# A change to a kernel

A Trainium2 kernel in raw Bass. Each change is traced through the code before it is run; then its result is given, and at the end why.

## The inputs

The reference program's inputs, by name, type and shape:

~~~text
dense_ctx: float32 [2048, 16]
ids: int32 [2048, 39]
tbl_0: float32 [1250, 16]
tbl_1: float32 [1250, 16]
tbl_2: float32 [125000, 16]
tbl_3: float32 [125000, 16]
tbl_4: float32 [12500, 16]
tbl_5: float32 [125000, 16]
tbl_6: float32 [125000, 16]
tbl_7: float32 [125000, 16]
tbl_8: float32 [1250, 16]
tbl_9: float32 [12500, 16]
tbl_10: float32 [12500, 16]
tbl_11: float32 [12500, 16]
tbl_12: float32 [12500, 16]
tbl_13: float32 [12500, 16]
tbl_14: float32 [1000, 16]
tbl_15: float32 [1000, 16]
tbl_16: float32 [125000, 16]
tbl_17: float32 [12500, 16]
tbl_18: float32 [1000, 16]
tbl_19: float32 [1000, 16]
tbl_20: float32 [1250, 16]
tbl_21: float32 [12500, 16]
tbl_22: float32 [1250, 16]
tbl_23: float32 [12500, 16]
tbl_24: float32 [12500, 16]
tbl_25: float32 [1250, 16]
tbl_26: float32 [125000, 16]
tbl_27: float32 [125000, 16]
tbl_28: float32 [1250, 16]
tbl_29: float32 [1250, 16]
tbl_30: float32 [12500, 16]
tbl_31: float32 [12500, 16]
tbl_32: float32 [12500, 16]
tbl_33: float32 [125000, 16]
tbl_34: float32 [125000, 16]
tbl_35: float32 [1250, 16]
tbl_36: float32 [125000, 16]
tbl_37: float32 [1250, 16]
tbl_38: float32 [1250, 16]
W_top1: float32 [272, 512]
b_top1: float32 [512]
W_top2: float32 [512, 256]
b_top2: float32 [256]
W_top3: float32 [256, 1]
L0_rec_w0: float32 [39, 39, 128]
L0_rec_w1: float32 [39, 64, 128]
L0_rec_w2: float32 [39, 64, 128]
L0_rec_b0: float32 [128]
L0_rec_b1: float32 [128]
L0_rec_b2: float32 [128]
~~~

## The kernel

This version passes the check below. Lines that stand in the diff are not repeated here, as marked.

~~~python
import concourse.bass as bass
from concourse import mybir
from contextlib import ExitStack
F32 = mybir.dt.float32
F32R = mybir.dt.float32r
I32 = mybir.dt.int32
ALU = mybir.AluOpType
ACT = mybir.ActivationFunctionType
BATCH, NF, D, S, K1 = 2048, 39, 16, 128, 64
DENSE, H1, H2 = 16, 512, 256
TB = 128
TILES = BATCH // TB
DC = 4
CPT = D // DC
N = DC * TB
R2 = 2 * NF
NO = 3
R0 = NO * NF
T0 = 7
LAST0 = 2 * NF
T1 = 20
# ... lines 22 to 33 stand in the diff
SPL = sorted(SPLIT)
PLAIN = [k for k in range(STEPS) if k not in SPLIT]
NS, NS_PRE = len(SPL), sum(L1B <= k < L2 for k in SPL)
# ... lines 37 to 44 stand in the diff
    return NS_PRE + NS * c + sum(s <= k for s in SPL) - (NS_PRE if end and k >= L2 else 0)
def group_no(c, layer, skipped=0):
# ... lines 47 to 53 stand in the diff
        def sb(name, shape, dt=F32):
            return ctx.enter_context(nc.sbuf_tensor(name, shape, dt))
        def pb(name, shape):
            return ctx.enter_context(nc.psum_tensor(name, shape, F32))
        def sem(name):
            return ctx.enter_context(nc.semaphore(name))
        ids_sb = sb("ids_sb", [TB, TILES, NF], I32)
        idx = sb("idx", [TB, NF], I32)
# ... lines 62 to 69 stand in the diff
        xk2 = sb("xk2", [128, N])
        P = sb("P", [128, RING, 2, N])
        Ph = sb("Ph", [128, RING, 2, N], F32R)
        Pl = sb("Pl", [128, RING, 2, N], F32R)
        w0 = sb("w0", [R0, T0, S])
        wp = sb("wp", [128, len(PLAIN), 2, S])
        wh = sb("wh", [128, NS, 2, S], F32R)
        wl = sb("wl", [128, NS, 2, S], F32R)
        bias = sb("bias", [S, 3])
        direct = sb("direct", [128, 3, DC, TB])
        half = sb("half", [128, 2, TB])
        feat = sb("feat", [128, 2, BATCH])
        ident = sb("ident", [128, 128])
        wt3 = sb("wt3", [128, H2 // 128])
        bt1 = sb("bt1", [128, H1 // 128])
        bt2 = sb("bt2", [128, H2 // 128])
        xflat = xb[:, :, :, :].rearrange("p q j n -> p (q j n)")
        at = [0]
# ... lines 88 to 94 stand in the diff
        wt1 = xt[:, 0:2, :]
        wt1d = xt[0:DENSE, 2, :]
        wt2 = xt[:, 3:5, :].rearrange("p a (b n) -> p (a b) n", n=H2)
        h1 = xt[:, 8:16, :].rearrange("p (u m) n -> p u m n", u=2)
# ... lines 99 to 108 stand in the diff
        weights_made = sem("weights_made")
        incident = sem("incident")
        idx_ready = sem("idx_ready")
        gathered = sem("gathered")
# ... lines 113 to 122 stand in the diff
        steps_done = sem("steps_done")
        squares_done = sem("squares_done")
        xk1_ready = sem("xk1_ready")
        xk2_ready = sem("xk2_ready")
        z_read = sem("z_read")
        folds = sem("folds")
        dense_in = sem("dense_in")
        mlp_in = sem("mlp_in")
        m1_ready = sem("m1_ready")
        m1_read = sem("m1_read")
        m2_ready = sem("m2_ready")
        m2_read = sem("m2_read")
        m3_ready = sem("m3_ready")
        m3_read = sem("m3_read")
        out_done = sem("out_done")
        block = ctx.enter_context(nc.Block())
        def dram_pair(k):
            if k >= L2:
# ... lines 141 to 158 stand in the diff
            sp.dma_start(wt2, wt2_d.rearrange("(t p) n -> p t n", p=128)).then_inc(mlp_in, 16)
            sp.wait_ge(products, CREDIT + all_steps - (PAIRS - PRE - 2))
            sp.dma_start(dense, dense_d).then_inc(dense_in, 16)
            sp.wait_ge(m3_read, BATCH // N)
            sp.dma_start(out.rearrange("(a n) o -> a (n o)", a=1), y_sb).then_inc(out_done, 16)
            sp.wait_ge(out_done, 16)
        @block.gpsimd
        def _(pool):
            for layer in range(3):
                pool.memset(direct[:, layer], 0.0).then_inc(folds, 3)
            pool.memset(ident[:, :], 0.0).then_inc(idx_ready, 1)
            pool.wait_ge(idx_ready, 1)
            pool.affine_select(out=ident[:, :], in_=ident[:, :], compare_op=ALU.not_equal, fill=1.0, base=0,
                               pattern=[[-1, 128]], channel_multiplier=1).then_inc(idx_ready, 1)
            pool.wait_ge(ids_in, 16)
            def settle():
                pool.sem_inc(settled, 1)
            def pick_ids(T):
                settle()
                pool.tensor_copy(idx[:, :], ids_sb[:, bass.ds(T, 1), :].rearrange("p a f -> p (a f)"))\
                    .then_inc(idx_ready, 1)
                pool.wait_ge(idx_ready, T + 3)
                settle()
            def gather(f):
                pool.indirect_dma_start(emb[:, f, :], None, tables[f],
                                        bass.IndirectOffsetOnAxis(ap=idx[:, f:f + 1], axis=0)).then_inc(gathered, 16)
            def split_emb(T):
                pool.wait_ge(gathered, (T + 1) * (16 * NF))
                settle()
                src = emb[:, :, :].rearrange("p f d -> p d f")
                pool.tensor_copy(emb2[:, :, 0, :].bitcast(F32R), src).then_inc(high_done, 1)
                pool.wait_ge(high_done, T + 1)
                pool.tensor_tensor(emb2[:, :, 1, :].bitcast(F32R), src, emb2[:, :, 0, :], ALU.subtract)\
                    .then_inc(emb2_ready, 1)
            def fold(n, layer, T, q):
                rows, col = {0: (slice(0, K1), 0), 1: (slice(K1, S), 0), 2: (slice(0, S), 1)}[layer]
                pool.wait_ge(z_read, Z_CREDIT + n + 1)
                r = direct[rows, layer]
                h = half[rows]
                f = feat[rows, col, bass.ds(T * TB, TB)]
                pool.tensor_tensor(h, r[:, 0:2], r[:, 2:4], ALU.add).then_inc(folds, 1)
                pool.wait_ge(folds, FOLD_CREDIT + 3 * n + 1)
                settle()
                if q == 0:
                    pool.tensor_tensor(f, h[:, 0], h[:, 1], ALU.add).then_inc(folds, 2)
                else:
                    pool.tensor_tensor(f, f, h[:, 0], ALU.add).then_inc(folds, 1)
                    pool.wait_ge(folds, FOLD_CREDIT + 3 * n + 2)
                    settle()
                    pool.tensor_tensor(f, f, h[:, 1], ALU.add).then_inc(folds, 1)
                pool.wait_ge(folds, FOLD_CREDIT + 3 * n + 3)
                settle()
            pick_ids(0)
            for f in range(NF):
                gather(f)
            split_emb(0)
            for g in range(2):
                fold(g, 0, 0, g)
            def tile(T, first=False, last=False):
                if not last:
                    pool.wait_ge(emb2_ready, T + 1)
                    pick_ids(T + 1)
                G = T * PER["group"] + 1
                for c in range(CPT):
                    skipped = int(last and c == CPT - 1)
                    if not (first and c == 0):
                        fold(G + group_no(c, 2, skipped), 2, T - (c == 0), (c - 1) % CPT)
                    if not last and c < 2:
                        for f in range(20 * c, min(20 * c + 20, NF)):
                            gather(f)
                        pool.wait_ge(gathered, 16 * (NF * (T + 1) + min(20 * c + 20, NF)))
                    fold(G + group_no(c, 1, skipped), 1, T, c)
                    if not last and c == 1:
                        pool.wait_ge(aux_ready, T * PER["aux"] + AUX * (c + 2) + 1)
                        split_emb(T + 1)
                    if not (last and c >= 2):
                        fold(G + group_no(c, 0), 0, T + (c + 2) // CPT, (c + 2) % CPT)
            tile(0, first=True)
            with pool.Fori(1, TILES - 1) as T:
                tile(T)
            tile(TILES - 1, last=True)
            fold(TILES * PER["group"] - 1, 2, TILES - 1, CPT - 1)
        @block.scalar
# ... lines 242 to 260 stand in the diff
            def relu(layer, chunk, n, before, z):
                lo, hi = slice(0, K1), slice(K1, S)
                b = bias[:, layer:layer + 1]
                if layer < 2:
                    xk, ready = ((xk1[:, chunk % 2], xk1_ready), (xk2, xk2_ready))[layer]
                    act.activation(xk[lo, :], z[lo], ACT.Relu, bias=b[lo])
                    act.activation(xk[hi, :], z[lo], ACT.Relu, bias=b[lo]).then_inc(ready, 1)
                rows_in = slice(0, S) if layer == 2 else hi
                rows_out = (lo, hi, slice(0, S))[layer]
# ... lines 270 to 287 stand in the diff
                G = T * PER["group"] + 1
                for c in range(CPT):
                    end = last and c == CPT - 1
# ... lines 291 to 313 stand in the diff
                            relu(2, c - 1, n, None if first and c == 1 else n - 3 + skipped, z_ps[:, (c - 1) % 2])
                        if k == RELU1_AT:
                            act.wait_ge(steps_done, T * PER["step"] + step_no(c, L1B - 1) + 1)
                            n = G + group_no(c, 1, skipped)
                            relu(1, c, n, None if first and c == 0 else n - 3 + skipped, z_ps[:, c % 2])
                        if k in SPLIT and not (end and L1B <= k < L2):
                            round_(T, step_no(c, k, end))
                        if k == RELU0_AT and not no0:
                            act.wait_ge(squares_done, T * CPT + c + 3)
                            n = G + group_no(c, 0)
                            relu(0, c + 2, n, n - (2 if first and c == 0 else 3), z0_ps)
            tile(0, first=True)
            with act.Fori(1, TILES - 1) as T:
                tile(T)
            tile(TILES - 1, last=True)
            act.wait_ge(steps_done, all_steps)
            n = TILES * PER["group"] - 1
            relu(2, CPT - 1, n, n - 2, z_ps[:, (CPT - 1) % 2])
            for s in range(BATCH // N + 2):
                if s < BATCH // N:
                    for m in range(H1 // 128):
# ... lines 335 to 364 stand in the diff
                    .then_inc(products, 1)
            def low(T, s, count):
                dve.wait_ge(rounded, T * PER["split"] + count)
                dve.tensor_tensor(Pl[:, s % RING], P[:, s % RING], Ph[:, s % RING], ALU.subtract)\
# ... lines 369 to 375 stand in the diff
            if L2 - 1 in SPLIT:
                low(0, PRE - 1, NS_PRE)
            def tile(T, last=False):
                for c in range(CPT):
                    end = last and c == CPT - 1
                    waiting = None
                    for k in range(STEPS):
                        if end and L1B <= k < L2:
                            if waiting:
                                low(T, *waiting)
                                waiting = None
                            continue
                        s = step_no(c, k, end)
                        if k == L1B:
                            dve.wait_ge(xk1_ready, T * CPT + c + 2)
# ... lines 391 to 397 stand in the diff
                        elif k < L2:
                            product(T, s, x_slot(c + 1, k - L1B), xk1[:, (c + 1) % 2])
                        else:
                            product(T, s, x_slot(c, k - L2), xk2[:, :])
                        if waiting:
                            low(T, *waiting)
                        waiting = (s, splits_to(c, k, end)) if k in SPLIT else None
                    if waiting:
                        low(T, *waiting)
            with dve.Fori(0, TILES - 1) as T:
                tile(T)
# ... lines 409 to 432 stand in the diff
                    for j in range(2):
                        m = pe.matmul(z, wp[:, PLAIN.index(k), j, :], P[:, s % RING, j, :], start=start and j == 0,
                                      stop=stop and j == 1)
                else:
                    q = SPL.index(k)
                    pe.wait_ge(rounded, T * PER["split"] + count)
                    for j in range(2):
                        for i, w in enumerate((wh, wl)):
                            pe.matmul(z, w[:, q, j, :], Ph[:, s % RING, j, :], start=start and i + j == 0, stop=False)
                    pe.wait_ge(low_ready, T * PER["split"] + count)
                    for j in range(2):
                        m = pe.matmul(z, wh[:, q, j, :], Pl[:, s % RING, j, :], start=False, stop=stop and j == 1)
                m.then_inc(steps_done, 1)
# ... lines 446 to 480 stand in the diff
                    end = last and c == CPT - 1
                    no0 = last and c >= 2
# ... lines 483 to 515 stand in the diff
                            pe.wait_ge(z_read, Z_CREDIT + G + group_no(c, 2) + 1)
                        if k == L2:
                            pe.wait_ge(z_read, Z_CREDIT + G + group_no(c, 1, skipped) + 1)
                        contract(T, step_no(c, k, end), k, splits_to(c, k, end),
                                 z_ps[:, (c + 1) % 2, :] if L1B <= k < L2 else z, k in (L1B, L2), k in (L1B - 1, STEPS - 1))
            tile(0, first=True)
            with pe.Fori(1, TILES - 1) as T:
                tile(T)
            tile(TILES - 1, last=True)
            groups = TILES * PER["group"]
            pe.wait_ge(z_read, Z_CREDIT + groups)
            pe.wait_ge(folds, FOLD_CREDIT + 3 * groups)
            pe.wait_ge(mlp_in, 3 * 16)
            for s in range(BATCH // N + 2):
                if s < BATCH // N:
                    cols = slice(s * N, (s + 1) * N)
# ... lines 532 to 538 stand in the diff
                            pe.wait_ge(dense_in, 16)
                        pe.matmul(o_, wt1d[:, m * 128:(m + 1) * 128], dense[:, cols], start=False, stop=True)\
                            .then_inc(m1_ready, 1)
                if 1 <= s <= BATCH // N:
                    pe.wait_ge(m1_read, 4 * s)
                    for m in range(H2 // 128):
# ... lines 545 to 551 stand in the diff
                    pe.wait_ge(m2_read, 2 * (s - 1))
# ... lines 553 to 559 stand in the diff
    import numpy as np
    import concourse.bacc as bacc
# ... lines 562 to 570 stand in the diff
    for t in range(T0):
        for r in range(NO):
            offset = NO * t + r
            if offset > NF // 2:
                continue
            j = (i + offset) % NF
            sel0[:, i, t, r, i] = 1
            sel0[:, j, t, r, i] = 1
            w0a[r, :, t] = w[i, j]
            if offset:
# ... lines 581 to 596 stand in the diff
        "dense": np.ascontiguousarray(a["dense_ctx"].T),
        "wt1": a["W_top1"], "bt1": np.ascontiguousarray(a["b_top1"].reshape(H1 // 128, 128).T),
        "wt2": a["W_top2"], "bt2": np.ascontiguousarray(a["b_top2"].reshape(H2 // 128, 128).T),
        "wt3": np.ascontiguousarray(a["W_top3"].reshape(H2 // 128, 128).T),
    }
    names = list(arrays)
    for f in range(NF):
        arrays[f"tbl_{f}"] = a[f"tbl_{f}"]
    nc = bacc.Bacc("TRN2", target_bir_lowering=False, num_devices=1)
# ... lines 606 to 610 stand in the diff
~~~

## The check

Each version is built for the chip and then run in the instruction-level simulator with its race detector on. The run must end, and the outputs must be finite and agree with the reference within bounds. A version can fail by a data race, a semaphore race, a deadlock, NaN or inf, wrong values, a read of memory that it has not written, or a refusal by the build. The simulator fills memory that was never written with NaN and refuses most reads of bytes that still belong to an earlier tile.

## Change 1, to the kernel above

~~~diff
--- before.py
+++ after.py
@@ -22,12 +22,11 @@
 PAIRS = T1 // 2
 PRE = 4
 L1B, L2, STEPS = PAIRS - PRE, PAIRS, 2 * PAIRS
-SPLIT = {0, 1, 2, 4, 5, 6, 7, 8, 10, 11, 12, 13, 15, 16, 17, 18}
-SEL_AHEAD, COPY_AHEAD = 6, 4
-assert SEL_AHEAD - 2 == PRE == COPY_AHEAD
+SPLIT = {0, 2, 4, 5, 7, 8, 10, 11, 13, 14, 16, 17, 18}
 RING = 4
 XSLOTS = PAIRS + PRE
-TRANSPOSE_AT, X2_AT = 0, 2
+TRANSPOSE_AT, X2_AT = 0, 1
+ROWS_AT, ROWS_COPY_AT = 2, 3
 SUM_AT = [3, 5, 7, 9, 11, 12, 14]
 SQUARE_LAG, CONTRACT_LAG = 2, 3
 RELU2_AT, RELU1_AT, RELU0_AT = 3, 9, 19
@@ -37,8 +36,9 @@
 CREDIT = 2
 FOLD_CREDIT = 9
 Z_CREDIT = 1
-AUX = 1 + T0
-PER = dict(step=STEPS * CPT, split=NS * CPT, group=3 * CPT, sel=PAIRS * CPT, aux=AUX * CPT)
+AUX = 2 + T0
+SCRATCH = 4
+PER = dict(step=STEPS * CPT, split=NS * CPT, group=3 * CPT, aux=AUX * CPT)
 def step_no(c, k, end=False):
     return PRE + STEPS * c + k - (PRE if end and k >= L2 else 0)
 def splits_to(c, k, end=False):
@@ -47,7 +47,9 @@
     return 3 * c + {2: 0, 1: 1, 0: 2}[layer] - skipped
 def x_slot(chunk, p):
     return PRE * (chunk % 2) + p if p < PRE else PRE + p
-def build(nc, ids, tables, sel0_d, sel1_d, inc_d, w0a_d, w0b_d, w1_d, w2_d, b_d, dense_d, wt1_d, bt1_d, wt2_d, bt2_d,
+def fills(T, c, p):
+    return 2 * T + c // 2 + 1 if p < PRE else CPT * T + c + 1
+def build(nc, ids, tables, x0_dram, sel0_d, inc_d, w0a_d, w0b_d, w1_d, w2_d, b_d, dense_d, wt1_d, bt1_d, wt2_d, bt2_d,
           wt3_d, out):
     ctx = ExitStack()
     with ctx:
@@ -62,8 +64,8 @@
         emb = sb("emb", [TB, NF, D])
         emb2 = sb("emb2", [TB, D, 2, NF])
         x2 = sb("x2", [R2, 2, N], F32R)
-        sel0 = sb("sel0", [R2, T0, R0], F32R)
-        sel1 = sb("sel1", [R2, T1, 128], F32R)
+        sel0 = sb("sel0", [R2, T0 + 1, R0], F32R)
+        rows_sb = sb("rows_sb", [NF, 2, N])
         sq = sb("sq", [R0, 2, N])
         xb = sb("xb", [128, XSLOTS, 2, N])
         xk1 = sb("xk1", [128, 2, N])
@@ -88,7 +90,7 @@
         def stage(rows, a, b):
             at[0] += a * b
             return xflat[0:rows, at[0] - a * b:at[0]].rearrange("p (a b) -> p a b", b=b)
-        sel0_st, sel1_st, inc = stage(R2, T0, R0), stage(R2, T1, 128), stage(R0, T0, NF)
+        sel0_st, inc = stage(R2, T0 + 1, R0), stage(R0, T0, NF)
         w0a_st, w0b_st = stage(R0, T0, S), stage(R0, T0, S)
         w_st = stage(128, NS, 2 * S).rearrange("p q (j m) -> p q j m", j=2)
         xt = xb[:, :, :, :].rearrange("p q j n -> p (q j) n")
@@ -99,10 +101,11 @@
         dense = xt[0:DENSE, 16:20, :].rearrange("p t n -> p (t n)")
         h2 = xt[:, 20:24, :].rearrange("p (u m) n -> p u m n", u=2)
         y_sb = xt[0:1, 24:28, :].rearrange("p t n -> p (t n)")
-        xb_ps = pb("xb_ps", [128, 2, 2, N])
-        z_ps = pb("z_ps", [128, 2, N])
-        z0_ps = pb("z0_ps", [128, N])
-        aux_ps = pb("aux_ps", [128, N])
+        ps = pb("ps", [128, 8, N])
+        z_ps = ps[:, 0:2, :]
+        z0_ps = ps[:, 2, :]
+        aux_ps = ps[:, 3:5, :]
+        m1_ps, m2_ps, m3_ps = ps[:, 4:8, :], ps[:, 0:2, :], ps[:, 3, :]
         ids_in = sem("ids_in")
         weights_in = sem("weights_in")
         parts_made = sem("parts_made")
@@ -113,10 +116,12 @@
         high_done = sem("high_done")
         emb2_ready = sem("emb2_ready")
         settled = sem("settled")
+        padded = sem("padded")
         aux_ready = sem("aux_ready")
         aux_read = sem("aux_read")
-        sel_ready = sem("sel_ready")
-        xb_copied = sem("xb_copied")
+        rows_written = sem("rows_written")
+        rows_settled = sem("rows_settled")
+        xb_in = [sem(f"xb_in_{q}") for q in range(XSLOTS)]
         products = sem("products")
         rounded = sem("rounded")
         low_ready = sem("low_ready")
@@ -141,18 +146,51 @@
                 return w2_d[:, 2 * (k - L2):2 * (k - L2) + 2, :]
             p = (k + PRE) % PAIRS
             return w1_d[:, 2 * p:2 * p + 2, :]
-        n_loads = 9 + STEPS
+        n_loads = 8 + STEPS
         all_steps = TILES * PER["step"]
         @block.sync
         def _(sp):
             sp.dma_start(ids_sb[:, :, :], ids.rearrange("(t p) f -> p t f", p=TB)).then_inc(ids_in, 16)
-            for dst, src in ((w0a_st, w0a_d), (w0b_st, w0b_d), (inc, inc_d), (sel0_st, sel0_d), (sel1_st, sel1_d),
+            for dst, src in ((w0a_st, w0a_d), (w0b_st, w0b_d), (inc, inc_d), (sel0_st, sel0_d),
                              (bias[:, :], b_d), (wt3[:, :], wt3_d), (bt1[:, :], bt1_d), (bt2[:, :], bt2_d)):
                 sp.dma_start(dst, src).then_inc(weights_in, 16)
             for q, k in enumerate(SPL):
                 sp.dma_start(w_st[:, q], dram_pair(k)).then_inc(weights_in, 16)
             for q, k in enumerate(PLAIN):
                 sp.dma_start(wp[:, q], dram_pair(k)).then_inc(weights_in, 16)
+            def write_rows(T, c):
+                sp.wait_ge(aux_read, T * PER["aux"] + AUX * c + 2)
+                sp.dma_start(x0_dram[c % SCRATCH, 0:NF, :], rows_sb[:, c % 2, :]).then_inc(rows_written, 16)
+                sp.wait_ge(rows_written, 16 * (T * CPT + c + 1))
+                sp.sem_inc(rows_settled, 1)
+            def spread(c, p):
+                q = x_slot(c, p)
+                for j in range(2):
+                    h = 4 * p + j
+                    src = x0_dram[c % SCRATCH, h:h + 3:2, :] if h + 2 < NF else x0_dram[c % SCRATCH, h:h + 1, :]
+                    n = src.shape[0]
+                    sp.dma_start(xb[j * K1:(j + 1) * K1, q, 0:n, :], src.unsqueeze(0).broadcast_to([K1, n, N]))\
+                        .then_inc(xb_in[q], 16)
+            sp.wait_ge(weights_made, 4)
+            sp.wait_ge(parts_made, 2)
+            for c in range(2):
+                write_rows(0, c)
+                for p in range(PRE if c else PAIRS):
+                    spread(c, p)
+            def tile(T, last=False):
+                for c in range(CPT):
+                    if not (last and c >= 2):
+                        write_rows(T, c + 2)
+                    if last and c == CPT - 1:
+                        continue
+                    for p in range(PAIRS):
+                        if last and c == 2 and p < PRE:
+                            continue
+                        sp.wait_ge(products, T * PER["step"] + step_no(c, L2 + p) + 1 + CREDIT)
+                        spread(c + 2 if p < PRE else c + 1, p)
+            with sp.Fori(0, TILES - 1) as T:
+                tile(T)
+            tile(TILES - 1, last=True)
             sp.wait_ge(products, CREDIT + PRE + all_steps - STEPS)
             sp.dma_start(wt1, wt1_d[0:256, :].rearrange("(t p) n -> p t n", p=128)).then_inc(mlp_in, 16)
             sp.dma_start(wt1d, wt1_d[256:272, :]).then_inc(mlp_in, 16)
@@ -242,19 +280,18 @@
         def _(act):
             act.wait_ge(weights_in, 16 * n_loads)
             act.activation(sel0[:, :, :], sel0_st, ACT.Copy).then_inc(parts_made, 1)
-            act.activation(sel1[:, :, :], sel1_st, ACT.Copy).then_inc(parts_made, 1)
             act.activation(wh[:, :, :, :], w_st, ACT.Copy).then_inc(parts_made, 1)
             act.activation(half[0:1, 0, 0:1], bias[0:1, 0:1], ACT.Copy).then_inc(z_read, Z_CREDIT)
-            def copy_x2(number, slot):
-                act.wait_ge(aux_ready, number + 1)
-                act.activation(x2[:, slot, :], aux_ps[0:R2, :], ACT.Copy).then_inc(aux_read, 1)
-            def square(number, t):
+            def copy_x2(T, number, slot):
+                act.wait_ge(aux_ready, T * PER["aux"] + number + 1)
+                act.activation(x2[:, slot, :], aux_ps[0:R2, number % 2, :], ACT.Copy).then_inc(aux_read, 1)
+            def copy_rows(T, number, slot):
+                act.wait_ge(aux_ready, T * PER["aux"] + number + 1)
+                act.activation(rows_sb[:, slot, :], aux_ps[0:NF, number % 2, :], ACT.Copy).then_inc(aux_read, 1)
+            def square(T, number, t):
                 rows = LAST0 if t == T0 - 1 else R0
-                act.wait_ge(aux_ready, number + 1)
-                act.activation(sq[0:rows, t % 2, :], aux_ps[0:rows, :], ACT.Square).then_inc(aux_read, 1)
-            def copy_xb(T, v, slot):
-                act.wait_ge(sel_ready, T * PER["sel"] + v + 1)
-                act.activation(xb[:, slot], xb_ps[:, v % 2], ACT.Copy).then_inc(xb_copied, 1)
+                act.wait_ge(aux_ready, T * PER["aux"] + number + 1)
+                act.activation(sq[0:rows, t % 2, :], aux_ps[0:rows, number % 2, :], ACT.Square).then_inc(aux_read, 1)
             def round_(T, s):
                 act.wait_ge(products, T * PER["step"] + s + 1 + CREDIT)
                 act.activation(Ph[:, s % RING], P[:, s % RING], ACT.Copy).then_inc(rounded, 1)
@@ -270,18 +307,14 @@
                 act.wait_ge(folds, FOLD_CREDIT + (3 * before + 1 if before is not None else 0))
                 act.activation(direct[rows_out, layer].rearrange("p d b -> p (d b)"), z[rows_in], ACT.Relu,
                                bias=b[rows_in]).then_inc(z_read, 1)
-            act.wait_ge(weights_made, 4)
             for g in range(2):
-                copy_x2(AUX * g, g)
+                copy_x2(0, AUX * g, g)
+                copy_rows(0, AUX * g + 1, g)
                 for t in range(T0):
-                    square(AUX * g + 1 + t, t)
-                for v in (0, 1) if g == 0 else range(2, PRE):
-                    copy_xb(0, v, v)
+                    square(0, AUX * g + 2 + t, t)
                 act.wait_ge(squares_done, g + 1)
                 relu(0, g, g, g - 1 if g else None, z0_ps)
             for s in range(PRE):
-                if s < COPY_AHEAD:
-                    copy_xb(0, PRE + s, x_slot(0, PRE + s))
                 if L1B + s in SPLIT:
                     round_(0, s)
             def tile(T, first=False, last=False):
@@ -291,23 +324,15 @@
                     no0 = last and c >= 2
                     skipped = int(end)
                     for k in range(STEPS):
-                        v = k + COPY_AHEAD
-                        if v < PAIRS and not (end and v >= L1B):
-                            if v < L1B:
-                                act.wait_ge(products, T * PER["step"] + step_no(c - 1, L2 + PRE + v) + 1 + CREDIT)
-                                copy_xb(T, PRE + PAIRS * c + v, x_slot(c, PRE + v))
-                            else:
-                                copy_xb(T, PRE + PAIRS * c + v, x_slot(c + 1, v - L1B))
-                        if v >= STEPS and not end:
-                            v -= STEPS
-                            act.wait_ge(products, T * PER["step"] + step_no(c, L2 + PRE + v) + 1 + CREDIT)
-                            copy_xb(T, PRE + PAIRS * (c + 1) + v, x_slot(c + 1, PRE + v))
-                        aux = T * PER["aux"] + AUX * (c + 2)
+                        aux = AUX * (c + 2)
                         if k == X2_AT and not no0:
-                            copy_x2(aux, c % 2)
+                            copy_x2(T, aux, c % 2)
+                        if k == ROWS_COPY_AT and not no0:
+                            act.wait_ge(rows_written, 16 * (T * CPT + c + 1))
+                            copy_rows(T, aux + 1, c % 2)
                         if k - SQUARE_LAG in SUM_AT and not no0:
                             t = SUM_AT.index(k - SQUARE_LAG)
-                            square(aux + 1 + t, t)
+                            square(T, aux + 2 + t, t)
                         if k == RELU2_AT and not (first and c == 0):
                             act.wait_ge(steps_done, T * PER["step"] + step_no(c - 1, STEPS - 1) + 1)
                             n = G + group_no(c, 2, skipped)
@@ -335,30 +360,33 @@
                         act.wait_ge(m1_ready, 4 * s + m + 1)
                         if s >= 2:
                             act.wait_ge(m2_ready, 2 * (s - 1))
-                        act.activation(h1[:, s % 2, m, :], xb_ps[:, m // 2, m % 2, :], ACT.Relu,
+                        act.activation(h1[:, s % 2, m, :], m1_ps[:, m, :], ACT.Relu,
                                        bias=bt1[:, m:m + 1]).then_inc(m1_read, 1)
                 if 1 <= s <= BATCH // N:
                     for m in range(H2 // 128):
                         act.wait_ge(m2_ready, 2 * (s - 1) + m + 1)
                         if s >= 3:
                             act.wait_ge(m3_ready, s - 2)
-                        act.activation(h2[:, (s - 1) % 2, m, :], z_ps[:, m, :], ACT.Relu,
+                        act.activation(h2[:, (s - 1) % 2, m, :], m2_ps[:, m, :], ACT.Relu,
                                        bias=bt2[:, m:m + 1]).then_inc(m2_read, 1)
                 if s >= 2:
                     act.wait_ge(m3_ready, s - 1)
-                    act.activation(y_sb[0:1, (s - 2) * N:(s - 1) * N], aux_ps[0:1, :], ACT.Copy).then_inc(m3_read, 1)
+                    act.activation(y_sb[0:1, (s - 2) * N:(s - 1) * N], m3_ps[0:1, :], ACT.Copy).then_inc(m3_read, 1)
         @block.vector
         def _(dve):
             dve.memset(half[:, 1, 0:1], 0.0).then_inc(products, CREDIT)
+            assert at[0] <= (XSLOTS - 1) * 2 * N
+            dve.memset(xb[K1:, x_slot(0, PAIRS - 1), 1, :], 0.0).then_inc(padded, 1)
+            dve.wait_ge(padded, 1)
             dve.wait_ge(weights_in, 16 * n_loads)
             dve.tensor_tensor(w0a_st, w0a_st, w0b_st, ALU.add).then_inc(weights_made, 1)
             dve.wait_ge(weights_made, 1)
             dve.tensor_scalar(w0[:, :, :], w0a_st, 0.5, None, ALU.mult).then_inc(weights_made, 1)
-            dve.wait_ge(parts_made, 3)
+            dve.wait_ge(parts_made, 2)
             dve.tensor_tensor(wl[:, :, :, :], w_st, wh[:, :, :, :], ALU.subtract).then_inc(weights_made, 1)
             dve.wait_ge(incident, 1)
             dve.wait_ge(weights_made, 2)
-            dve.scalar_tensor_tensor(out=w0[0:NF, 0, :], in0=aux_ps[0:NF, 0:S], scalar=-0.5, in1=w0a_st[0:NF, 0, :],
+            dve.scalar_tensor_tensor(out=w0[0:NF, 0, :], in0=aux_ps[0:NF, 0, 0:S], scalar=-0.5, in1=w0a_st[0:NF, 0, :],
                                      op0=ALU.mult, op1=ALU.add).then_inc(weights_made, 1)
             def product(T, s, slot, xk):
                 dve.tensor_tensor(P[:, s % RING], xb[:, slot], xk.unsqueeze(1).broadcast_to([128, 2, N]), ALU.mult)\
@@ -369,7 +397,7 @@
                     .then_inc(low_ready, 1)
             dve.wait_ge(xk1_ready, 1)
             for s in range(PRE):
-                dve.wait_ge(xb_copied, s + 1)
+                dve.wait_ge(xb_in[s], 32)
                 product(0, s, s, xk1[:, 0])
                 if s and L1B + s - 1 in SPLIT:
                     low(0, s - 1, sum(L1B <= q < L1B + s for q in SPL))
@@ -391,7 +419,8 @@
                         if k == L2:
                             dve.wait_ge(xk2_ready, T * CPT + c + 1)
                         if k < L2:
-                            dve.wait_ge(xb_copied, T * PER["sel"] + PRE + PAIRS * c + k + 1)
+                            ch, p = (c, PRE + k) if k < L1B else (c + 1, k - L1B)
+                            dve.wait_ge(xb_in[x_slot(ch, p)], 32 * fills(T, ch, p))
                         dve.wait_ge(steps_done, T * PER["step"] + s - RING + 1)
                         if k < L1B:
                             product(T, s, x_slot(c, PRE + k), xk1[:, c % 2])
@@ -409,24 +438,20 @@
             tile(TILES - 1, last=True)
         @block.tensor
         def _(pe):
-            def transposes(quarter):
+            def transposes(number, quarter):
                 for d in range(DC):
-                    m = pe.transpose(aux_ps[0:R2, d * TB:(d + 1) * TB],
+                    m = pe.transpose(aux_ps[0:R2, number % 2, d * TB:(d + 1) * TB],
                                      emb2[:, quarter * DC + d, :, :].rearrange("p a f -> p (a f)"), ident[:, :])
                 m.then_inc(aux_ready, 1)
-            def sums(t, slot):
-                rows = LAST0 if t == T0 - 1 else R0
-                pe.matmul(aux_ps[0:rows, :], sel0[:, t, 0:rows], x2[:, slot, :], start=True, stop=True)\
+            def sums(number, t, slot):
+                rows = LAST0 if t >= T0 - 1 else R0
+                pe.matmul(aux_ps[0:rows, number % 2, :], sel0[:, t, 0:rows], x2[:, slot, :], start=True, stop=True)\
                     .then_inc(aux_ready, 1)
             def contract0(t):
                 rows = LAST0 if t == T0 - 1 else R0
-                m = pe.matmul(z0_ps[:, :], w0[0:rows, t, :], sq[0:rows, t % 2, :], start=t == 0, stop=t == T0 - 1)
+                m = pe.matmul(z0_ps, w0[0:rows, t, :], sq[0:rows, t % 2, :], start=t == 0, stop=t == T0 - 1)
                 if t == T0 - 1:
                     m.then_inc(squares_done, 1)
-            def select(v, p, slot):
-                for j in range(2):
-                    m = pe.matmul(xb_ps[:, v % 2, j, :], sel1[:, 2 * p + j, :], x2[:, slot, :], start=True, stop=True)
-                m.then_inc(sel_ready, 1)
             def contract(T, s, k, count, z, start, stop):
                 if k not in SPLIT:
                     pe.wait_ge(products, T * PER["step"] + s + 1 + CREDIT)
@@ -446,35 +471,31 @@
             pe.wait_ge(weights_in, 16 * n_loads)
             pe.wait_ge(weights_made, 1)
             for t in range(T0):
-                m = pe.matmul(aux_ps[0:NF, 0:S], inc[:, t, :], w0a_st[:, t, :], start=t == 0, stop=t == T0 - 1)
+                m = pe.matmul(aux_ps[0:NF, 0, 0:S], inc[:, t, :], w0a_st[:, t, :], start=t == 0, stop=t == T0 - 1)
             m.then_inc(incident, 1)
             pe.wait_ge(weights_made, 4)
-            pe.wait_ge(parts_made, 2)
+            pe.wait_ge(parts_made, 1)
             pe.wait_ge(idx_ready, 2)
             pe.wait_ge(emb2_ready, 1)
             for g in range(2):
+                number = AUX * g
                 if g:
-                    pe.wait_ge(aux_read, AUX * g)
-                transposes(g)
+                    pe.wait_ge(aux_read, number - 1)
+                transposes(number, g)
+                pe.wait_ge(aux_read, number + 1)
+                sums(number + 1, T0, g)
                 for t in range(T0):
-                    pe.wait_ge(aux_read, AUX * g + 1 + t)
-                    sums(t, g)
+                    pe.wait_ge(aux_read, number + 1 + t)
+                    sums(number + 2 + t, t, g)
                     if t:
                         if t == 1:
                             pe.wait_ge(z_read, Z_CREDIT + g)
+                        pe.wait_ge(aux_read, number + 2 + t)
                         contract0(t - 1)
                 pe.wait_ge(aux_read, AUX * (g + 1))
                 contract0(T0 - 1)
-                for v in (0, 1) if g == 0 else range(2, PRE):
-                    if v >= 2:
-                        pe.wait_ge(xb_copied, v - 1)
-                    select(v, v, 0)
-            for s in range(-2, PRE):
-                v = s + SEL_AHEAD
-                pe.wait_ge(xb_copied, v - 1)
-                select(v, v, 0)
-                if s >= 0:
-                    contract(0, s, L1B + s, sum(L1B <= q <= L1B + s for q in SPL), z_ps[:, 0, :], s == 0, False)
+            for s in range(PRE):
+                contract(0, s, L1B + s, sum(L1B <= q <= L1B + s for q in SPL), z_ps[:, 0, :], s == 0, False)
             def tile(T, first=False, last=False):
                 G = T * PER["group"] + 1
                 for c in range(CPT):
@@ -483,33 +504,26 @@
                     skipped = int(end)
                     z = z_ps[:, c % 2, :]
                     for k in range(STEPS):
-                        v = k + SEL_AHEAD
-                        cv = c
-                        if v >= STEPS:
-                            v, cv = v - STEPS, c + 1
-                        if v < PAIRS and not (end and (cv > c or v >= L1B)):
-                            n = PRE + PAIRS * cv + v
-                            pe.wait_ge(xb_copied, T * PER["sel"] + n - 1)
-                            if v < L1B:
-                                select(n, PRE + v, cv % 2)
-                            else:
-                                select(n, v - L1B, (cv + 1) % 2)
-                        aux = T * PER["aux"] + AUX * (c + 2)
+                        number = AUX * (c + 2)
+                        aux = T * PER["aux"] + number
                         if k == TRANSPOSE_AT and not no0:
                             pe.wait_ge(emb2_ready, T + 1 + (c + 2) // CPT)
-                            pe.wait_ge(aux_read, aux)
-                            transposes((c + 2) % CPT)
+                            pe.wait_ge(aux_read, aux - 1)
+                            transposes(number, (c + 2) % CPT)
+                        if k == ROWS_AT and not no0:
+                            pe.wait_ge(aux_read, aux + 1)
+                            sums(number + 1, T0, c % 2)
                         if k - CONTRACT_LAG in SUM_AT and not no0:
                             t = SUM_AT.index(k - CONTRACT_LAG)
                             if t == 0:
                                 n = G + group_no(c - 1, 0) if not (first and c == 0) else 1
                                 pe.wait_ge(z_read, Z_CREDIT + n + 1)
-                            pe.wait_ge(aux_read, aux + 2 + t)
+                            pe.wait_ge(aux_read, aux + 3 + t)
                             contract0(t)
                         if k in SUM_AT and not no0:
                             t = SUM_AT.index(k)
                             pe.wait_ge(aux_read, aux + 1 + t)
-                            sums(t, c % 2)
+                            sums(number + 2 + t, t, c % 2)
                         if end and L1B <= k < L2:
                             continue
                         if k == L1B and not (first and c == 0):
@@ -532,7 +546,7 @@
                     for m in range(H1 // 128):
                         if s:
                             pe.wait_ge(m1_read, 4 * (s - 1) + m + 1)
-                        o_ = xb_ps[:, m // 2, m % 2, :]
+                        o_ = m1_ps[:, m, :]
                         for t in range(2):
                             pe.matmul(o_, wt1[:, t, m * 128:(m + 1) * 128], feat[:, t, cols], start=t == 0, stop=False)
                         if s == 0 and m == 0:
@@ -545,7 +559,7 @@
                         if s >= 2:
                             pe.wait_ge(m2_read, 2 * (s - 2) + m + 1)
                         for t in range(H1 // 128):
-                            i = pe.matmul(z_ps[:, m, :], wt2[:, t, m * 128:(m + 1) * 128], h1[:, (s - 1) % 2, t, :],
+                            i = pe.matmul(m2_ps[:, m, :], wt2[:, t, m * 128:(m + 1) * 128], h1[:, (s - 1) % 2, t, :],
                                           start=t == 0, stop=t == H1 // 128 - 1)
                         i.then_inc(m2_ready, 1)
                 if s >= 2:
@@ -553,7 +567,7 @@
                     if s >= 3:
                         pe.wait_ge(m3_read, s - 2)
                     for t in range(H2 // 128):
-                        i = pe.matmul(aux_ps[0:1, :], wt3[:, t:t + 1], h2[:, (s - 2) % 2, t, :],
+                        i = pe.matmul(m3_ps[0:1, :], wt3[:, t:t + 1], h2[:, (s - 2) % 2, t, :],
                                       start=t == 0, stop=t == H2 // 128 - 1)
                     i.then_inc(m3_ready, 1)
 def kernel(**inputs):
@@ -562,9 +576,9 @@
     from concourse.bass_utils import run_bass_kernel_spmd
     a = {k: np.ascontiguousarray(v) for k, v in inputs.items()}
     i = np.arange(NF)
-    sel0 = np.zeros((2, NF, T0, NO, NF), np.float32)
+    sel0 = np.zeros((2, NF, T0 + 1, NO, NF), np.float32)
+    sel0[:, i, T0, 0, i] = 1
     inc = np.zeros((NO, NF, T0, NF), np.float32)
-    sel1 = np.zeros((2, NF, T1, 2, K1), np.float32)
     w = a["L0_rec_w0"]
     w0a = np.zeros((NO, NF, T0, S), w.dtype)
     w0b = np.zeros((NO, NF, T0, S), w.dtype)
@@ -581,16 +595,13 @@
                 w0b[r, :, t] = w[j, i]
                 inc[r, i, t, i] = 1
                 inc[r, i, t, j] = 1
-    for t in range(T1):
-        for j in range(2):
-            sel1[:, min(2 * t + j, NF - 1), t, j] = 1
     def tiled(w):
         p = np.zeros((2 * T1, K1, S), w.dtype)
         p[:NF] = w
         return np.ascontiguousarray(p.reshape(T1, 2 * K1, S).transpose(1, 0, 2))
     arrays = {
         "ids": a["ids"],
-        "sel0": sel0.reshape(R2, T0, R0), "sel1": sel1.reshape(R2, T1, 128), "inc": inc.reshape(R0, T0, NF),
+        "sel0": sel0.reshape(R2, T0 + 1, R0), "inc": inc.reshape(R0, T0, NF),
         "w0a": w0a.reshape(R0, T0, S), "w0b": w0b.reshape(R0, T0, S),
         "w1": tiled(a["L0_rec_w1"]), "w2": tiled(a["L0_rec_w2"]),
         "b": np.ascontiguousarray(np.stack([a["L0_rec_b0"], a["L0_rec_b1"], a["L0_rec_b2"]], axis=1)),
@@ -606,5 +617,6 @@
     ap = {k: nc.dram_tensor(f"{k}_in", v.shape, mybir.dt.from_np(v.dtype), kind="ExternalInput").ap()
           for k, v in arrays.items()}
     out = nc.dram_tensor("y_out", (BATCH, 1), F32, kind="ExternalOutput").ap()
-    build(nc, ap["ids"], [ap[f"tbl_{f}"] for f in range(NF)], *[ap[k] for k in names[1:]], out)
+    x0_dram = nc.dram_tensor("x0_dram", (SCRATCH, NF, N), F32, kind="Internal").ap()
+    build(nc, ap["ids"], [ap[f"tbl_{f}"] for f in range(NF)], x0_dram, *[ap[k] for k in names[1:]], out)
     return run_bass_kernel_spmd(nc, [{f"{k}_in": v for k, v in arrays.items()}], core_ids=[0]).results[0]["y_out"]
~~~

### Trace

1. Hunks in order.
   - Constants: `SPLIT` 13 entries, `X2_AT`=1, `ROWS_AT`=2, `ROWS_COPY_AT`=3, `AUX`=9, `SCRATCH`=4, no `PER["sel"]`; new `fills`.
   - Buffers: `sel1` gone, `sel0` gains a plane, `rows_sb` added, staging shortened.
   - PSUM: one `ps` of 8 banks with views; `aux_ps` has two banks.
   - Semaphores: `padded`, `rows_written`, `rows_settled`, 14 `xb_in`; two removed.
   - SP: 28 loads, `write_rows`, `spread`, a `Fori`.
   - ACT: `copy_rows` replaces `copy_xb`; `weights_made` wait dropped.
   - DVE: pad memset, `xb_in` waits.
   - PE: `sums(T0)` replaces `select`, aux waits moved.
   - MLP views and host arrays, internal DRAM `x0_dram`.

2. Space and setup counts. Per partition, `sel1` frees 10240 B; `wh`+`wl` free 6144; `wp` adds 3072, `rows_sb` 4096, `sel0` 468, so SBUF shrinks. Eight listed loads plus 20 weight pairs equals `8 + STEPS`. `parts_made` reaches 2 (sel0, wh). PE waits count 1, for sel0; wh, which it also reads, is covered by its wait for `weights_made` 4, since DVE waits `parts_made` 2 before making `wl`. The `names[1:]` order sel0, inc, w0a matches the signature after `x0_dram`.

3. Is staging free before `spread` writes xb? SP waits `weights_made` 4 and `parts_made` 2. Count 4 needs `wl` (reads `w_st`), the w0a adds and `incident` (PE read `inc`); count 2 covers `sel0_st`. All staging readers are done. ACT's removed wait guarded its xb writes, which are gone; its aux reads follow `aux_ready`, raised after PE waited for `weights_made` 4.

4. Pad. In `spread`, p=9: j=0 gives h=36, slice 36:39:2, rows 36 and 38; j=1 gives h=37, h+2=39, one row. So `xb[64:128, 13, 1]` is never loaded. The memset writes exactly `x_slot(0,9)`=13, plane 1. Staging uses 936+273+1792+3328=6329 elements, below 13·1024=13312. Zero is never overwritten before the last product, and DVE waits `padded`. General rows 4p+2·plane+j match `tiled`, whose tile 2p+plane holds rows 2·tile+j. Values agree.

5. DMA operands. Destination [64,n,512] and source broadcast [64,n,512] have equal shapes; only the source repeats, which the Trainium skill's DMA page permits. Dim 0 of the destination steps partitions. Runs are 2 KiB, so descriptor counts are small.

6. Fill counts. Slots 0..7 hold p<4 by parity, slots 8..13 are single. Two DMAs add 32 per fill. For T=0, c=0, k=6: chunk 1, p=0, slot 4, `fills`=1, filled in the prologue. For T=5, c=3, k=7: chunk 4, p=1, slot 1, 2·5+2+1=13; global chunk 24 is the 13th even chunk. For p≥4, global chunk 4T+c is fill 4T+c+1. Layer 2 products have no `xb_in` wait: the same slot was waited for by DVE in its layer 1 product earlier.

7. Could increments of two fills meet one wait? The refill of a slot follows `products` reaching `step_no(c, L2+p)+1+CREDIT`, and that product came after DVE saw the full earlier count. Thus the 32s never mix, and the overwrite of xb follows its last read. In the last tile, c=1 spreads chunk 3 p<4, c=2 spreads chunk 3 p≥4, and c=3 nothing; every consumed slot is filled.

8. DRAM slots. `write_rows(T,c+2)` waits `aux_read` for T·36+9(c+2)+2, exactly the row copy. SP then waits `rows_written` before any spread reads it, as the Trainium skill's DMA page requires for a dependent DMA. Rewriting slot (c+2)%4 touches chunk c-2's rows; their last spread fed products that SP already waited for. Writes are issued one at a time, so `rows_written` has no mixed increments. ACT's rewrite of `rows_sb[c%2]` waits 16(4T+c+1), chunk c's store; prologue slots are fresh.

9. Aux double buffer. 36 per tile is even, so static `number % 2` is the true parity. Transposes wait aux-1, meaning number-2 was read. Row sum waits aux+1, covering x2 and number-1. `sums(t)` waits aux+1+t, reader of number+t. Contract waits aux+3+t, its square done. In the prologue, g=1: transposes wait 8, sums wait 10+t, contract(t-1) waits 11+t, the last 18. All equal the required counts; PE write and ACT read lie in different banks, so the PSUM collision rule is met.

10. Is `sq[t%2]` overwritten early? contract0(t-2) must precede sums(t). Contracts run at k=6,8,10,12,14,15,17; sums at 3,5,7,9,11,12,14. For t=5, both fall at k=12 and contract0(3) is coded first; for t=6, k=14 likewise. PE matmuls complete in order by the skill, so `aux_ready` covers the read.

11. Split schedule. The prologue has k=6..9; 7 and 8 are split, `NS_PRE`=2. DVE issues low(1) with count 1 at s=2 and low(2) with count 2 at s=3; k=9 is plain. k=19 is plain and k=5 split; the last chunk flushes `waiting` at k=6. Ring writes still wait `steps_done` for s-4, and PE's split steps imply the round and low reads finished.

12. Deadlock? ACT k=1 needs PE's k=0 transposes, after chunk c-1's steps. ACT k=3 needs PE's k=2 row sum, coded before contract 2; contract 0 needs low(0), issued after product 1, and contract 1 is plain. Those products need spreads from SP iteration c-1, ahead of `write_rows(c+2)`. ACT's store wait for chunk c concerns an earlier SP iteration. PE k=14 needs square(4) at ACT k=13, whose sum is at PE k=11; PE k=17 needs ACT k=16, fed at PE k=14. For c=2, `emb2_ready` T+2 depends on Pool after `aux_ready` 28 (c=1 transposes) and layer 1 relu of c=1, both earlier. No cycle closes.

13. MLP overlays. Weight loads into slots 0..2 follow chunk 2's last product (offset 64); dense in slots 8, 9 waits all-4, past steps 74 and 75. m1 uses banks 4..7, m2 0..1, m3 3; PE waits all `z_read`, behind every ACT aux read. The views do not overlap each other.

14. Row values. `sel0[:, i, T0, 0, i]=1` for both halves sums high and low into rows 0..38; columns up to 78 are zero, and ACT copies 39 rows. More steps now use plain fp32, so precision does not drop.

15. Weighing: no fault was found. The riskiest access is the DMA refill of xb by `spread`, closed by `sp.wait_ge(products, ... step_no(c, L2 + p) + 1 + CREDIT)` and DVE's `xb_in` count. The forecast is a pass, with some room for an unseen builder rule on the broadcast DMA.

Verdict before the run: it passes the check (chance of passing: 86 in 100).

### Result

The version passed the check.

## Why change 1 passed

A near version read memory that it had not written, or went out of bounds:

~~~text
RuntimeError: Attempt to read data for sbuf tensor xb (id: 14) accessed memory that's partially uninitialized
~~~

From that version to this one:

~~~diff
--- before.py
+++ after.py
@@ -117,4 +117,5 @@
         emb2_ready = sem("emb2_ready")
         settled = sem("settled")
+        padded = sem("padded")
         aux_ready = sem("aux_ready")
         aux_read = sem("aux_read")
@@ -375,4 +376,7 @@
         def _(dve):
             dve.memset(half[:, 1, 0:1], 0.0).then_inc(products, CREDIT)
+            assert at[0] <= (XSLOTS - 1) * 2 * N
+            dve.memset(xb[K1:, x_slot(0, PAIRS - 1), 1, :], 0.0).then_inc(padded, 1)
+            dve.wait_ge(padded, 1)
             dve.wait_ge(weights_in, 16 * n_loads)
             dve.tensor_tensor(w0a_st, w0a_st, w0b_st, ALU.add).then_inc(weights_made, 1)
~~~

The easiest place to break was the odd field count. `NF` is 39, but ten pairs with two planes and two partition halves make 40 rows. The old selection, `sel1[:, min(2 * t + j, NF - 1), t, j] = 1`, repeated row 38 for the fortieth, and `copy_xb` wrote whole slots. In `spread`, p=9 and j=1 give h=37. Since `h + 2 < NF` is false, one row is sent, so `xb[64:128, 13, 1, :]` gets no DMA. `product` still reads the whole slot through `xb[:, slot]`.

`dve.memset(xb[K1:, x_slot(0, PAIRS - 1), 1, :], 0.0)` writes exactly that block. Staging ends at 6329 elements, below 13 · 1024 = 13312, so it never reaches slot 13. No later fill touches the block, and `dve.wait_ge(padded, 1)` orders the memset before DVE's products. `tiled` leaves the matching weights zero, so finite zeros add nothing.

The near version lacks only `padded`, the assert, the memset and its wait. Its message names `xb` as "partially uninitialized"; the reader is likely the product of slot 13. The deciding rule, that bytes must be written before they are read, comes from the check and the message. Refills elsewhere are held by `sp.wait_ge(products, ...)` and the DVE wait on `xb_in`.

The trace in hindsight. The forecast was right. Step 4 decided it: it found the block no DMA loads, the memset that covers it, and the staging bound. The final step ranked the refill of `xb` as the riskiest access; steps 6 and 7 had closed that from the code. The pass settles for the build and the simulator the doubt about the broadcast DMA, and agrees with the deadlock walk of step 12. Behaviour on the chip is not run.

To carry over. When whole-tile copies are replaced by DMAs that stop at a real row count, compare the bytes each DMA writes with the bytes the consumer reads, and find who writes the remainder before the first read.
